# A change to a kernel

A Trainium2 kernel in raw Bass. Each change is traced through the code before it is run; then its result is given, and at the end why.

## The inputs

From the reference program:

~~~python
kernel_name = 'mk_gps_d2_gnn_r8_6b84e8'
~~~

The reference program's inputs, by name, type and shape:

~~~text
x: float32 [1250, 768]
src: int32 [20000]
dst: int32 [20000]
L0_gnn_W: float32 [64, 64]
L0_gnn_attn_l: float32 [1, 12, 64]
L0_gnn_attn_r: float32 [1, 12, 64]
L0_gnn_W_res: float32 [64, 64]
L0_mix_w_qkv: float32 [768, 2304]
L0_mix_w_proj: float32 [768, 768]
L0_mix_b_proj: float32 [768]
L0_ffn_router_w: float32 [8, 768]
L0_ffn_router_b: float32 [8]
L0_ffn_expert_w: float32 [8, 768, 768]
L0_ffn_expert_b: float32 [8, 768]
L1_gnn_W1: float32 [768, 768]
L1_gnn_b1: float32 [768]
L1_gnn_W2: float32 [768, 768]
L1_gnn_b2: float32 [768]
L1_mix_w_qkv: float32 [768, 2304]
L1_mix_w_proj: float32 [768, 768]
L1_mix_b_proj: float32 [768]
L1_ffn_Wg: float32 [8, 768]
L1_ffn_bg: float32 [8]
L1_ffn_W1: float32 [8, 768, 384]
L1_ffn_b1: float32 [8, 384]
L1_ffn_W2: float32 [8, 384, 768]
L1_ffn_b2: float32 [8, 768]
~~~

## The kernel

This version passes the check below. Parts that the changes do not touch are left out, as marked.

~~~python
import concourse.bass as bass
from concourse import mybir
F32 = mybir.dt.float32
FR = mybir.dt.float32r
BF16 = mybir.dt.bfloat16
F16 = mybir.dt.float16
I32 = mybir.dt.int32
U32 = mybir.dt.uint32
ALU = mybir.AluOpType
ACT = mybir.ActivationFunctionType
AX = mybir.AxisListType
P = 128
N = 1250
NT, T = 10, 125
C = 768
KC = C // P
E = 20000
ET = E // T
H, D = 12, 64
NP = H // 2
DW = D + 1
AR = 44
RCH = [(0, 313), (313, 313), (626, 312), (938, 312)]
NE = 8
FH = 384
KT = NT * 2
ET_MAX = (2 * N + NE * (P - 1)) // P
ET_MAX += ET_MAX % 2
ETC = ET_MAX + 2
CH = [(0, 418), (418, 416), (834, 416)]
XNB = 3
LN_AT = {L: L * NT for L in range(4)}
PA = 112
XGROUPS = [(0, 2), (2, 6), (6, 10)]
HC = C // 2
LN_EPS = 1e-5
SLOPE = 0.2
TINY = 1e-37
LOWEST = -3e38
ROUND_P = float(3 << 29)
MAGIC = float(3 << 22)
WD = 50
NW = N // WD
KW = WD * NT
WB = 4
SLOTS = 3
TURNS = -(-ET // SLOTS)
TBITS = 1024
ETP = TURNS * SLOTS
WSLOTS = 6
DEN_AT = {3: (1, 3), 7: (5, 7), 9: (9,)}
RSLOTS = 3
DCH = [(0, 4), (4, 4), (8, 2)]
UNITS = [(c, p) for c in range(len(DCH)) for p in range(NP)]
LATE = DCH[-1][0]
LN1_IN = {(c + 1) * NP + 1 + i: DCH[c][0] + i for c in range(len(DCH) - 1) for i in range(DCH[c][1])}
LR_AT = 384
LG_AT = 64
RG = 4
DMAX = 4 * T
QC = [(o, 250) for o in range(0, N, 250)]
YB = {1: 4}
class Jobs:
    def __init__(self):
        self.owner, self.at = [], {}
    def add(self, name, owners):
        self.at[name] = len(self.owner)
        self.owner += owners
    def filled(self, m):
        return sum(o is not None for o in self.owner[:m + 1])
    def emptied(self, who, m):
        return sum(o == who for o in self.owner[:m + 1])
def plan_jobs():
# ... lines 74 to 131 left out
def graph_transformer(nc, xn_d, y_d, x, src, dst, gW, gWT, gWresT, attnT, w0, wp0, bp0, rwT, rb, ewT, eb,
                      W1, b1c, W2, b2, w1, wp1, bp1, fgT, fbg, fW1, fb1, fW2, fb2, out):
    J = plan_jobs()
    cursor = [(nc.sbuf_base + 63) // 32 * 32]
    def sb(name, shape, dt=F32):
        n = 1
        for s in shape[1:]:
            n *= s
        n *= 2 if dt in (BF16, F16) else 4
        t = nc.alloc_sbuf_tensor_at(name, shape, dt, offset=cursor[0])
        cursor[0] += (n + 31) // 32 * 32
        return t[:]
    PS = nc.alloc_psum_tensor("PS", [P, 8, 512], F32)[:]
    X = sb("X", [T, NT, C])
    xt_base = cursor[0]
    XT = sb("XT", [P, KC, N])
    at_base = cursor[0]
    AT = sb("AT", [T, NT, N], FR)
    ident = sb("ident", [P, P])
    ones = sb("ones", [P, P])
    onesr = sb("onesr", [P, P], FR)
    pick = sb("pick", [P, 2])
    stats = sb("stats", [T, NT, 12])
    mv = sb("mv", [T, NT, 2])
    std = sb("std", [T, NT])
    rstd = sb("rstd", [T, NT])
    gt_base = cursor[0]
    U = sb("U", [T, NT, H])
    P2 = sb("P2", [T, NT, H])
    pref = sb("pref", [T, NE])
    pcol = sb("pcol", [P, 1])
    k128 = sb("k128", [T, 32])
    tq = sb("tq", [T, NT])
    io128 = sb("io128", [T, P], BF16)
    before = sb("before", [T, T], BF16)
    onesb = sb("onesb", [T, T], BF16)
    runs = sb("runs", [T, NE, NT])
    tqk = sb("tqk", [T, KT])
    IDXA = sb("IDXA", [T, KT], U32)
    GW = sb("GW", [T, 2, NT])
    RWA = sb("RWA", [P, 2 * KC * NE + P // RG - NE])
    RWS = RWA[:, 0:2 * KC * NE].rearrange("p (n k e) -> p n k e", n=2, k=KC)
    fold = sb("fold", [P, NE])
    RBI = sb("RBI", [T, 2, NE])
    LG = sb("LG", [T, NT, NE])
    DT = sb("DT", [T, NT])
    base = cursor[0]
    top = nc.sbuf_usable_end // 32 * 32
    cursor[0] = top - XNB * C * 4
    XN = sb("XN", [T, XNB, C])
    cursor[0] = top - XNB * C * 4
    ARW = sb("ARW", [AR, N])
    cursor[0] = top - XNB * C * 4
# ... lines 185 to 190 left out
    cursor[0] = top - XNB * C * 4 - 8192
    EI = sb("EI", [80, 4, T], I32)
    EF = sb("EF", [80, 4, T])
    ES = sb("ES", [T, 2, ETP])
    SBL = sb("SBL", [T, ETP])
# ... lines 196 to 200 left out
    assert cursor[0] <= top - XNB * C * 4
    cursor[0] = base
    WS = sb("WS", [P, 2, KC * C])
    small = cursor[0]
    VR = sb("VR", [T, NT, NP, 2, D + 1])
    KVB = sb("KVB", [P, NP, P + 2])
    TK = sb("TK", [T, 2, HC])
    assert cursor[0] <= top - XNB * C * 4 - 8192, cursor[0]
    cursor[0] = small
    QT = sb("QT", [P, KC, N])
    cursor[0] = at_base
    KR = sb("KR", [T, NT, C])
    TQ = sb("TQ", [P, 2, 2, 418])
    BB = sb("BB", [T, C])
    LO = sb("LO", [T, 3, C])
    LD = sb("LD", [T, 2, 2 * 3 * 2])
    assert cursor[0] <= at_base + NT * N * 4
    cursor[0] = base
    RBS1 = sb("RB_1", [T, 2, DMAX])
    cursor[0] = base
    cursor[0] = base + 5024
    OHK = sb("OHK", [T, SLOTS, KW], BF16)
    OHS = sb("OHS", [T, SLOTS, P], BF16)
    zeros = sb("zeros", [T, P], BF16)
    assert cursor[0] <= base + 5024 + 4 * 2 * DMAX * 4
    cursor[0] = rb_base = base + 5024 + 4 * 2 * DMAX * 4 + 2 * DMAX * 4 + 4 * P * 4 + 64
    RBS = [sb("RB_0", [T, 2, DMAX])]
    F = sb("F", [T, NT, H, DW])
    ut_base = cursor[0]
    UT = sb("UT", [P, 2, 2, DMAX])
    LR = {1: sb("LR1", [P, 2, T])}
    assert cursor[0] <= top - XNB * C * 4 - 8192 - 4512, cursor[0]
    cursor[0] = top - XNB * C * 4 - 8192 - 4512
    WBD = sb("WBD", [P, 2 * P])
    attn_sb = sb("attn_sb", [D, 2 * H])
    vv = sb("vv", [P, 2 * H])
    iok = sb("iok", [T, KW], F16)
    gidx = sb("gidx", [80, 2, NW])
    gidx_i = sb("gidx_i", [80, 2, NW], I32)
    tidx = sb("tidx", [80, 2])
    tidx_i = sb("tidx_i", [80, 2], I32)
    mnx = sb("mnx", [80, 2, 2])
    hit = sb("hit", [80, 2, 2, NW])
    rng = sb("rng", [2 * NW, 1])
    span = sb("span", [1, 8, NW])
    table = sb("table", [1, 3, NW], I32)
    assert cursor[0] <= top - XNB * C * 4 - 8192
    cursor[0] = base + 5024
    WRA = sb("WRA", [T, 4, 2, DMAX])
    RBS += [RBS1, sb("RB_2", [T, 2, DMAX])]
    N1 = sb("N1", [T, 4, P])
    RDN = sb("RDN", [T, 4, 2])
    assert cursor[0] <= rb_base, (cursor[0], rb_base)
    cursor[0] = top - XNB * C * 4 - 8192
    WRB = sb("WRB", [T, WSLOTS - 4, 2, DMAX])
    assert cursor[0] <= top - XNB * C * 4
    WR = [WRA[:, i] for i in range(4)] + [WRB[:, i] for i in range(WSLOTS - 4)]
    cursor[0] = small
    RS = sb("RS", [T, 10, NT, NE])
    R1 = sb("R1", [T, 8, NT])
    SEL = sb("SEL", [T, NE, NT], BF16)
    SUMS = sb("SUMS", [T, NE, NT], BF16)
    CG = sb("CG", [T, NE, NT])
    EB4 = sb("EB4", [T, 4, NE])
    POS = sb("POS", [T, NT, 2])
    TB = sb("TB", [T, 2, KT])
    TL = sb("TL", [T, KT])
    OHR = sb("OHR", [T, KT, P], BF16)
    ot_base = cursor[0]
    LR[2] = sb("LR2", [P, 2, T])
    cursor[0] = ot_base
    OT = sb("OT", [T, KT, ETC])
    TV = sb("TV", [T, KT, 2, ETC], BF16)
    TOKF = sb("TOKF", [P, ETC])
    DROW = sb("DROW", [1, N])
    TOK = sb("TOK", [P, ETC])
    XE = sb("XE", [1, ETC, NE])
    XT1 = sb("XT1", [1, 4, ETC])
    TAB = sb("TAB", [1, 3, ETC], I32)
    IDXF = sb("IDXF", [P, 2])
    IDX = sb("IDX", [P, 2], U32)
    eb_base = cursor[0]
    SX = sb("SX", [P, 2], U32)
    GPB = sb("GPB", [T, 3, 2, NT], BF16)
    GR = sb("GR", [T, 2, NT])
    TVG = sb("TVG", [T, KT, 4, ETC], BF16)
    GTE = sb("GTE", [P, ETC])
    SIDX = sb("SIDX", [P, ETC])
    cursor[0] = eb_base
    EBB1 = sb("EBB1", [P, NE, C])
    assert cursor[0] <= top - XNB * C * 4
    cursor[0] = xt_base
    XG = sb("XG", [P, 2, C])
    XGT = sb("XGT", [P, 2, KC, P])
    YS = sb("YS", [P, 2, C])
    assert cursor[0] <= at_base
    cursor[0] = at_base
    BH = sb("BH", [P, NE, FH])
    HR = sb("HR", [P, 2, FH])
    HT = sb("HT", [P, FH // P, P])
    EBB3 = sb("EBB3", [P, NE, C])
    assert cursor[0] <= at_base + NT * N * 4
    cursor[0] = small
    QK = sb("QK", [P, KC, N])
    K2 = sb("K2", [P, 2, 418])
    JK = sb("JK", [P, 2, 418])
# ... lines 307 to 309 left out
    cursor[0] = yg_base
    BB1 = sb("BB1", [T, 2, C])
    assert cursor[0] <= top - XNB * C * 4
    cursor[0] = gt_base
    SQQ = sb("SQQ", [P, 2, KC, len(QC)])
    SQK = sb("SQK", [P, 2, KC, 3])
    S4 = sb("S4", [P, 4, KC])
    SC = sb("SC", [P, 6, KC])
    assert cursor[0] <= gt_base + NT * 2 * H * 4
    EBB = {1: EBB1, 3: EBB3}
    cursor[0] = base + KC * C * 4
    HH = sb("HH", [T, 2, NT, C], FR)
    hf_base = cursor[0]
    assert hf_base >= yg_base + 2 * C * 4
    HF = sb("HF", [T, 2, HC])
    ta_base = cursor[0]
    LR[3] = sb("LR3", [P, 2, T])
    cursor[0] = ta_base
    TA = sb("TA", [P, 2, 418])
    B1C = sb("B1C", [P, KC])
    assert cursor[0] <= top - 5024, cursor[0]
    cursor[0] = hf_base
    DG = sb("DG", [T, NT, T])
    assert cursor[0] <= top - XNB * C * 4
    cursor[0] = top - 5024
    DB = sb("DB", [P, N])
# ... lines 336 to 357 left out
    tn_filled, tn_emptied, lr_filled, lr_emptied, lg_filled, lg_emptied, dg_ready = (sem(s) for s in (
        "tn_filled", "tn_emptied", "lr_filled", "lr_emptied", "lg_filled", "lg_emptied", "dg_ready"))
# ... lines 360 to 379 left out
    def bank(m):
        return PS[:, m % 8, :]
    def xn_stores(L, b):
        return 32 * (len(range(b, NT, XNB)) * (1 if L == 1 else 2))
    block_ctx = nc.Block()
    block = block_ctx.__enter__()
    R_ROWS = -(-H * N // C)
    TRR = [(t, q) for t in range(NT) for q in range(2)]
# ... lines 388 to 393 left out
    def arrived(u):
        return 16 * sum(copies[v] for v in range(u + 1) if slot_of[v] == slot_of[u])
# ... lines 396 to 400 left out
    def _(sp):
        def x_group(g):
            t0, t1 = XGROUPS[g]
            xs = x[t0 * T:t1 * T, :].rearrange("(t p) c -> p t c", p=T)
            sp.dma_start(X[0:PA, t0:t1, :], xs[0:PA]).then_inc(x_in[g], 16)
            sp.dma_start(X[PA:T, t0:t1, :], xs[PA:T]).then_inc(x_in[g], 16)
# ... lines 407 to 421 left out
        def unit_left(u):
            sp.wait_ge(pe_filled, J.filled(used[u]))
        def expert_loads(L, u0, u1):
            sp.wait_ge(tab_ready, 1 if L == 1 else 2)
            for e in range(2, NE + (1 if L == 1 else 0)):
                first = nc.sync.value_load(TAB[0:1, 1, e - 1:e], min_val=0, max_val=ET_MAX)
                sp.wait_ge(y_filled[L], first + 1)
                load(u0 + e)
# ... lines 430 to 446 left out
        for n, (w, b) in enumerate(((rwT, rb), (fgT, fbg))):
            sp.dma_start(RWS[:, n], w.rearrange("(k p) e -> p k e", p=P)).then_inc(small_in, 16)
            sp.dma_start(RBI[:, n], b.partition_broadcast(T)).then_inc(small_in, 16)
        spare = 2 * N // P * P
        sp.dma_start(y_d[spare:, :], x[0:ET_MAX * P - spare, :]).then_inc(y_cleared, 16)
# ... lines 452 to 454 left out
        for u, (c, p) in enumerate(UNITS):
# ... lines 456 to 458 left out
            sp.dma_start(RBS[u % RSLOTS][:, :, 0:nt * T],
                         rows_d[2 * p:2 * p + 2, t0 * T:(t0 + nt) * T].partition_broadcast(T)).then_inc(rb_in[u % RSLOTS], 16)
        sp.wait_ge(fin_dve, len(UNITS))
        load(U_EW)
# ... lines 463 to 493 left out
    def _(pool):
        nc.gpsimd.memset(ident, 0.0).then_inc(pool_step, 1)
        pool.wait_ge(pool_step, 1)
        nc.gpsimd.affine_select(out=ident, in_=ident, compare_op=ALU.not_equal, fill=1.0, base=0,
                                pattern=[[-1, P]], channel_multiplier=1).then_inc(consts, 1)
        nc.gpsimd.iota(pref_i, pattern=[[-1, NE]], base=NE, channel_multiplier=0).then_inc(consts, 1)
        nc.gpsimd.iota(pcol_i, pattern=[[1, 1]], base=0, channel_multiplier=1).then_inc(consts, 1)
        nc.gpsimd.iota(k128_i, pattern=[[P, 32]], base=0, channel_multiplier=0).then_inc(consts, 1)
        nc.gpsimd.iota(tq_i, pattern=[[1, NT]], base=0, channel_multiplier=0).then_inc(consts, 1)
        nc.gpsimd.iota(io128_i, pattern=[[1, P]], base=0, channel_multiplier=0).then_inc(consts, 1)
        nc.gpsimd.iota(gidx_i, pattern=[[WD, 2], [WD, NW]], base=0, channel_multiplier=0).then_inc(consts, 1)
        nc.gpsimd.iota(tidx_i, pattern=[[80, 2]], base=0, channel_multiplier=1).then_inc(consts, 1)
        nc.gpsimd.iota(iok_i, pattern=[[1, KW]], base=0, channel_multiplier=0).then_inc(consts, 1)
        pool.wait_ge(w_ready, 2 * NT * len(UNITS))
        for t in range(NT):
            d = AT[:, t, t * T:(t + 1) * T]
            nc.gpsimd.tensor_tensor(d, d.bitcast(F32), ident[0:T, 0:T], ALU.add).then_inc(loops, 1)
        def gather(L, n, b):
            tok = TOK[:, bass.ds(n, 1)]
            nc.gpsimd.tensor_tensor(IDXF[:, b:b + 1], tok, ones[:, 0:1], ALU.mult)
            pool.drain()
            nc.gpsimd.tensor_copy(IDX[:, b:b + 1], IDXF[:, b:b + 1])
            pool.drain()
            fetch(L, b)
        def fetch(L, b):
            nc.gpsimd.indirect_dma_start(out=XG[:, b, :], out_offset=None, in_=xn_d,
                                         in_offset=bass.IndirectOffsetOnAxis(ap=IDX[:, b:b + 1], axis=0)
                                         ).then_inc(xg_in[L][b], 16)
        def first_gathers(L, k):
            for b in range(XNB):
                pool.wait_ge(xn_out[b], xn_stores(L, b))
            pool.wait_ge(tok_ready, k)
            for a in range(2):
                fetch(L, a)
            pool.wait_ge(tab_ready, k)
# ... lines 529 to 549 left out
        def add_rows(n, a, landed):
            pool.wait_ge(ys_ready, n + 1)
            for b, count in landed:
                pool.wait_ge(ys_out[3][b], count * 16)
            nc.gpsimd.sem_inc(pool_step, 1)
            nc.gpsimd.indirect_dma_start(out=y_d, out_offset=bass.IndirectOffsetOnAxis(ap=SX[:, a:a + 1], axis=0),
                                         in_=YS[:, a, :], in_offset=None, compute_op=ALU.add).then_inc(ys_out[3][a], 16)
        def gather3(k, b):
            pool.wait_ge(idx_ready, k)
            nc.gpsimd.sem_inc(pool_step, 1)
            fetch(3, b)
# ... lines 561 to 587 left out
    def _(pe):
        def begin(m):
            for k in range(m - 8, -1, -1):
                if k % 8 == m % 8 and J.owner[k]:
                    pe.wait_ge(act_emptied if J.owner[k] == "act" else dve_emptied, J.emptied(J.owner[k], k))
                    break
            return bank(m)
        def transpose_tile(L, t, m):
            pe.wait_ge(xn_ready, L * NT + t + 1)
            for b in range(2):
                ps = begin(m + b)
                for k in range(3):
                    last = nc.tensor.transpose(ps[:, k * T:(k + 1) * T],
                                               XN[:, t % XNB, (3 * b + k) * P:(3 * b + k + 1) * P], ident[0:T, 0:T])
                last.then_inc(pe_filled, 1)
        def weights(u):
            pe.wait_ge(w_in[slot_of[u]], arrived(u))
            return W3[slot_of[u]]
        def rows(m0, lhsT, w, t, halves=2, last_inc=None):
            for b in range(halves):
                ps = begin(m0 + b)
                for k in range(KC):
                    last = nc.tensor.matmul(ps[0:T, 0:HC], lhsT[:, k, t * T:(t + 1) * T], w[:, k, b * HC:(b + 1) * HC],
                                            start=(k == 0), stop=(k == KC - 1))
                last.then_inc(pe_filled, 1)
        def columns(m0, w, rhs):
            for q in range(KC):
                for c, (o, n) in enumerate(CH):
                    ps = begin(m0 + 3 * q + c)
                    for k in range(KC):
                        last = nc.tensor.matmul(ps[:, 0:n], w[:, k, q * P:(q + 1) * P], rhs[:, k, o:o + n],
                                                start=(k == 0), stop=(k == KC - 1))
                    last.then_inc(pe_filled, 1)
        pe.wait_ge(consts, 1)
        transpose_tile(0, 0, J.at["lnt0_0"])
        for t in range(NT):
# ... lines 624 to 642 left out
            if t == 2:
                pe.wait_ge(ranged, 2)
                ps = begin(J.at["rng"])
                nc.tensor.transpose(ps[0:1, 0:2 * NW], rng, ident[0:2 * NW, 0:2 * NW]).then_inc(pe_filled, 1)
                pe.wait_ge(gw_in, 48)
                ps = begin(J.at["attn_vec"])
                nc.tensor.matmul(ps[:, 0:2 * H], wide, attn_sb, start=True, stop=True).then_inc(pe_filled, 1)
        pe.wait_ge(vz_ready, 1)
        for b in range(2):
# ... lines 652 to 669 left out
        ps = begin(J.at["att_max"])
        nc.tensor.matmul(ps[:, 0:1], sel44, gmax[:, 4:5], start=True, stop=True).then_inc(pe_filled, 1)
        w = weights(2)
        pe.wait_ge(table_ready, 1)
        turns_of = {}
        for q in range(KC):
# ... lines 676 to 683 left out
            if q == 1:
                pe.wait_ge(arw_ready, 1)
                ps = begin(J.at["att_cols"])
                for k in range(NT):
                    last = nc.tensor.transpose(ps[0:T, k * H:(k + 1) * H], ARW[0:H, k * T:(k + 1) * T], ident[0:H, 0:H])
                last.then_inc(pe_filled, 1)
        pe.wait_ge(dve_emptied, J.emptied("dve", J.at[f"q0_{KC - 1}"] + 2))
        def linear(t):
            for b in range(2):
                ps = begin(J.at[f"lin{t}"] + b)
                for p in range(3):
                    last = nc.tensor.matmul(ps[0:T, p * (P + 2):(p + 1) * (P + 2)], QT[:, 3 * b + p, t * T:(t + 1) * T],
                                            KVB[:, 3 * b + p, :], start=True, stop=True)
                last.then_inc(pe_filled, 1)
        def turned_rows(t):
            for b in range(2):
                ps = begin(J.at[f"lint{t}"] + b)
                pe.wait_ge(lo_ready, 2 * t + b + 1)
                for k in range(3):
                    last = nc.tensor.transpose(ps[:, k * T:(k + 1) * T], LO[:, t % 3, (3 * b + k) * P:(3 * b + k + 1) * P],
                                               ident[0:T, 0:T])
                last.then_inc(pe_filled, 1)
        def projected(t):
            pe.wait_ge(act_emptied, J.emptied("act", J.at[f"lint{t}"] + 1))
            rows(J.at[f"proj0_{t}"], QT, w, t)
# ... lines 709 to 723 left out
        def turn_round(r):
            t, q = TRR[r]
            if r >= 2:
                pe.wait_ge(tr_emptied, r - 1)
            ps = PS[0:T, 6 + r % 2, :]
            for k in range(3):
                last = nc.tensor.matmul(ps[:, k * P:(k + 1) * P], XT[:, 3 * q + k, t * T:(t + 1) * T], WBD[:, 0:P],
                                        start=True, stop=True)
            last.then_inc(tr_filled, 1)
        formed_r = nc.tensor.alloc_register("formed_r")
        nc.tensor.reg_mov(formed_r, 0)
        for w in range(NW):
            ps = PS[:, w % WB, 0:KW]
            def counted(first):
                formed = nc.tensor.snap(formed_r, min_val=0, max_val=2 * SLOTS * TURNS * NW)
                for k in range(SLOTS):
                    pe.wait_ge(oh_ready, formed + 2 * k + 2)
                    nc.tensor.matmul(ps, OHS[:, k, :], OHK[:, k, :], start=(first and k == 0), stop=True,
                                     skip_group_check=True).then_inc(oh_free, 1)
                nc.tensor.reg_alu(formed_r, formed_r, 2 * SLOTS, ALU.add)
            if w < len(TRR):
                turn_round(w)
            if w >= WB:
                pe.wait_ge(at_ready, w - WB + 1)
            counted(True)
            with nc.tensor.Fori(1, turns_of[w]):
                counted(False)
            nc.tensor.matmul(ps[:, 0:16], zeros, zeros[:, 0:16], start=False, stop=True,
                             skip_group_check=True).then_inc(acc_done, 1)
        pe.wait_ge(tr_emptied, len(TRR))
        pe.wait_ge(f_ready, 1)
        def turned_unit(u):
            c, p = UNITS[u]
            t0, nt = DCH[c]
            if u:
                pe.wait_ge(fin_dve, u)
            for i in range(nt):
                t = t0 + i
                nc.tensor.matmul(PS[0:T, 6, i * P:(i + 1) * P], XT[:, p, t * T:(t + 1) * T], WBD[:, P:], start=True, stop=True)
            pe.wait_ge(ut_ready, 2 * u + 2)
            for i in range(nt):
                nc.tensor.matmul(PS[0:T, 5, 2 * i:2 * i + 2], UT[:, u % 2, 1, i * T:(i + 1) * T], pick, start=True, stop=True)
            for i in range(nt):
                last = nc.tensor.transpose(PS[0:T, 4, i * P:(i + 1) * P], UT[:, u % 2, 0, i * T:(i + 1) * T], ident)
            last.then_inc(fin_pe, 1)
        pe.wait_ge(small_in, 64)
        def turned_half(t, b):
            if b == 0:
                pe.wait_ge(xn_ready, LN_AT[1] + t + 1)
                if 0 < t < LATE:
                    pe.wait_ge(lr_emptied, t)
            elif t < LATE:
                pe.wait_ge(tn_emptied, 2 * t + 1)
            ps = PS[:, 7 if t < LATE else 2 * (t - LATE) + b, :]
            for k in range(3):
                last = nc.tensor.transpose(ps[:, k * T:(k + 1) * T],
                                           XN[:, t % XNB, (3 * b + k) * P:(3 * b + k + 1) * P], ident[0:T, 0:T])
            last.then_inc(tn_filled, 1)
        def logit_rows(n, ps, t):
            for k in range(KC):
                g = k % RG
                last = nc.tensor.matmul(ps[g * (P // RG):(g + 1) * (P // RG), :], RWA[:, (n * KC + k) * NE:(n * KC + k) * NE + P // RG],
                                        XT[:, k, t * T:(t + 1) * T], start=(k < RG), stop=(k + RG >= KC),
                                        tile_position=(0, g * (P // RG)))
            return last
        def logit_rows1(t):
            pe.wait_ge(tn_emptied, 2 * t + 2)
            if 0 < t <= LATE:
                pe.wait_ge(lr_emptied, t)
            ps = PS[:, 6, 0:T] if t > LATE else PS[:, 7, LR_AT:LR_AT + T]
            logit_rows(0, ps, t).then_inc(lr_filled, 1)
        def logits1(t):
            pe.wait_ge(lr_emptied, t + 1)
            nc.tensor.matmul(PS[0:T, 4 if t > LATE else 5, LG_AT + t * NE:LG_AT + (t + 1) * NE], LR[1 if t < LATE else 2][:, t % 2, :], fold, start=True,
                             stop=True).then_inc(lg_filled, 1)
        for u, (c, p) in enumerate(UNITS):
            n = DCH[c][1] * T
            for s in range(NT):
                k = u * NT + s
                num, den = PS[:, 2 * (u % 2), 0:n], PS[:, 2 * (u % 2) + 1, 0:n]
                if s == 0 and u >= 2:
                    pe.wait_ge(ut_ready, 2 * (u - 2) + 1)
                pe.wait_ge(w_ready, 2 * k + 2)
                for j in range(2):
                    last = nc.tensor.matmul(num[j * D:(j + 1) * D], F[:, s, 2 * p + j, 0:D], WR[k % WSLOTS][:, j, 0:n],
                                            start=(s == 0), stop=(s == NT - 1), tile_position=(0, j * D))
                if s == NT - 1:
                    last.then_inc(acc_full, 1)
                if s == 3 and u >= 2:
# ... lines 813 to 831 left out
        turned_unit(len(UNITS) - 1)
        for t in range(LATE, NT):
            for b in range(2):
                turned_half(t, b)
        for t in range(LATE, NT):
            logit_rows1(t)
        for t in range(LATE, NT):
            logits1(t)
        pe.wait_ge(lg_emptied, NT)
        def route(L):
            k = 1 if L == 1 else 2
            pe.wait_ge(sel_ready, k)
            ps = begin(J.at[f"rank{L}"])
            n = NT * NE
            nc.tensor.matmul(ps[0:T, 0:n], before, SEL.rearrange("p e t -> p (e t)"), start=True, stop=False)
            nc.tensor.matmul(ps[0:T, 0:n], onesb, SUMS.rearrange("p e t -> p (e t)"), start=False, stop=True)
            nc.tensor.matmul(ps[0:T, n:n + NE], onesb, SUMS[:, :, NT - 1], start=True, stop=True).then_inc(pe_filled, 1)
            ps = begin(J.at[f"tokens{L}"])
            pe.wait_ge(tv_ready, k)
# ... lines 851 to 858 left out
        def turn(L, n, a, wait_in, copied=None):
# ... lines 860 to 868 left out
            for k in range(KC):
                last = nc.tensor.transpose(PS[:, b0 + k // 3, (k % 3) * P:(k % 3 + 1) * P], XG[:, a, k * P:(k + 1) * P], ident)
            last.then_inc(turned_n[L], 1)
        def weights_of(L, n, u0):
            e = nc.tensor.value_load(TAB[0:1, 0, bass.ds(n, 1)], min_val=0, max_val=NE - 1)
            c = copies[u0]
            pe.wait_ge(w_in[0], (e // 2) * (16 * c) + arrived(u0))
            pe.wait_ge(w_in[1], ((e + 1) // 2) * (16 * c) + (arrived(u0 + 1) - 16 * c))
            return e % 2
# ... lines 878 to 881 left out
        def expert0(n, a, free=None):
            slot = weights_of(1, n, U_EW)
            pe.wait_ge(xgt_ready[1], n + 2)
            pe.wait_ge(y_free[1], n + 1 if free is None else free)
            for b in range(2):
                for k in range(KC):
                    last = nc.tensor.matmul(PS[:, 4 + 2 * a + b, 0:HC], XGT[:, a, k, :],
                                            WS[:, bass.ds(slot, 1), k * C + b * HC:k * C + (b + 1) * HC].rearrange("p a b -> p (a b)"),
                                            start=(k == 0), stop=(k == KC - 1))
            last.then_inc(y_filled[1], 1)
# ... lines 892 to 960 left out
        for t in range(NT + 4):
# ... lines 962 to 976 left out
            if t >= 4:
                pe.wait_ge(act_emptied, J.emptied("act", J.at[f"lr3_{t - 4}"]))
                ps = begin(J.at[f"lg3_{t - 4}"])
                nc.tensor.matmul(ps[0:T, 0:NE], LR[3][:, t % 2, :], fold, start=True, stop=True).then_inc(pe_filled, 1)
        route(3)
        pe.wait_ge(tab_ready, 2)
        turns3 = nc.tensor.value_load(TAB[0:1, 2, 0:1], min_val=1, max_val=ET_MAX // 2 - 1)
        over3 = nc.tensor.value_load(TAB[0:1, 2, 1:2], min_val=1, max_val=2)
        FC = FH // P
        def hidden(n, a, copied=None, free=None):
            slot = weights_of(3, n, U_FF)
            pe.wait_ge(xgt_ready[3], n + 2 if copied is None else copied)
            if not isinstance(n, int):
                pe.wait_ge(hid_summed[3], n if free is None else free)
            for k in range(KC):
                last = nc.tensor.matmul(PS[:, 2 + a, 0:FH], XGT[:, a, k, :],
                                        WS[:, bass.ds(slot, 1), k * FH:(k + 1) * FH].rearrange("p a b -> p (a b)"),
                                        start=(k == 0), stop=(k == KC - 1))
            last.then_inc(hid_filled[3], 1)
        def turn_hidden(n, a):
            pe.wait_ge(hid_ready[3], n + 1)
            pe.wait_ge(ht_ready[3], n + 1)
            for k in range(FC):
                last = nc.tensor.transpose(PS[:, 4, k * P:(k + 1) * P], HR[:, a, k * P:(k + 1) * P], ident)
            last.then_inc(ht_filled[3], 1)
        def expert1(n, a):
            e = nc.tensor.value_load(TAB[0:1, 0, bass.ds(n, 1)], min_val=0, max_val=NE - 1)
            slot = e % 2
            pe.wait_ge(ht_ready[3], n + 2)
            pe.wait_ge(y_free[3], n + 1)
            for b in range(2):
                for k in range(FC):
                    o = KC * FH + k * C + b * HC
                    last = nc.tensor.matmul(PS[:, 5 + b, 0:HC], HT[:, k, :],
                                            WS[:, bass.ds(slot, 1), o:o + HC].rearrange("p a b -> p (a b)"),
                                            start=(k == 0), stop=(k == FC - 1))
            last.then_inc(y_filled[3], 1)
# ... lines 1014 to 1037 left out
    def _(act):
        def full(m):
            act.wait_ge(pe_filled, J.filled(m))
            return bank(m)
        def root(L, t):
            act.wait_ge(ln_var, LN_AT[L] + t + 1)
            nc.scalar.activation(std[:, t:t + 1], std[:, t:t + 1], ACT.Sqrt).then_inc(ln_std, 1)
        def turned_tile(L, t):
            for b in range(2):
                ps = full(J.at[f"lnt{L}_{t}"] + b)
                nc.scalar.activation(XT[:, 3 * b:3 * b + 3, t * T:(t + 1) * T],
                                     ps[:, 0:3 * T].rearrange("p (k n) -> p k n", k=3), ACT.Copy).then_inc(act_emptied, 1)
        def lower_exp(tmp, ps, m_sem):
            nc.scalar.activation(tmp, ps, ACT.Relu, scale=-1.0)
            nc.scalar.drain()
            nc.scalar.activation(tmp, tmp, ACT.Exp, scale=-1.0).then_inc(m_sem, 1)
# ... lines 1054 to 1095 left out
        def empty_round(r):
            t, q = TRR[r]
            act.wait_ge(tr_filled, r + 1)
            for k in range(6):
                h = 6 * q + k
                nc.scalar.activation(F[:, t, h, 0:D], PS[0:T, 6 + r % 2, k * D:(k + 1) * D], ACT.Copy, scale=P2[:, t, h:h + 1])
            nc.scalar.drain().then_inc(tr_emptied, 1)
# ... lines 1103 to 1110 left out
        def keep_rows(L, t):
            b = t % XNB
            act.wait_ge(xn_ready, L * NT + t + 1)
            act.dma_start(xn_d[t * T:t * T + PA, :], XN[0:PA, b, :]).then_inc(xn_out[b], 16)
            act.dma_start(xn_d[t * T + PA:(t + 1) * T, :], XN[PA:T, b, :]).then_inc(xn_out[b], 16)
        def empty_half(t, b):
            act.wait_ge(tn_filled, 2 * t + b + 1)
            ps = PS[:, 7 if t < LATE else 2 * (t - LATE) + b, :]
            nc.scalar.activation(XT[:, 3 * b:3 * b + 3, t * T:(t + 1) * T],
                                 ps[:, 0:3 * T].rearrange("p (k n) -> p k n", k=3), ACT.Copy).then_inc(tn_emptied, 1)
        def empty_rows(t):
            act.wait_ge(lr_filled, t + 1)
            ps = PS[:, 6, 0:T] if t > LATE else PS[:, 7, LR_AT:LR_AT + T]
            nc.scalar.activation(LR[1 if t < LATE else 2][:, t % 2, :], ps, ACT.Copy).then_inc(lr_emptied, 1)
        for u, (c, p) in enumerate(UNITS):
            nt = DCH[c][1]
# ... lines 1127 to 1160 left out
        def route(k):
            act.wait_ge(gexp_in, k)
            nc.scalar.activation(RS[:, 1], RS[:, 0], ACT.Exp).then_inc(gexp_out, 1)
            act.wait_ge(gates_ready, k)
            nc.scalar.activation(TV[:, :, 1, :], OT, ACT.Copy, scale=pcol[0:T, :]).then_inc(tv_ready, 1)
        def columns_of(L, n, a, turned=None, used=None):
            act.wait_ge(turned_n[L], n + 2 if turned is None else turned)
            b0 = 2 * a if L == 1 else 0
            if not isinstance(n, int):
                act.wait_ge(y_filled[L] if L == 1 else hid_filled[L], n if used is None else used)
            for b in range(2):
                nc.scalar.activation(XGT[:, a, 3 * b:3 * b + 3, :], PS[:, b0 + b, 0:3 * P].rearrange("p (k n) -> p k n", k=3),
                                     ACT.Copy)
            nc.scalar.drain().then_inc(xgt_ready[L], 1)
        def store(n, a):
            act.wait_ge(y_free[1], n + 3)
            act.dma_start(y_d[bass.ds(n * P, P), :], YS[:, a, :]).then_inc(ys_out[1][a], 16)
# ... lines 1178 to 1196 left out
        def q1_column(c, q):
            o, n = QC[c]
            ps = full(J.at[f"q1a_{c}"] + q if q < 3 else J.at[f"q1b_{c}"] + q - 3)
            nc.scalar.activation(QK[:, q, o:o + n], ps[:, 0:n], ACT.Copy, accum_out=SQQ[:, 0, q, c:c + 1])
            nc.scalar.activation(JK[:, q % 2, 0:n], ps[:, 0:n], ACT.Square, accum_out=SQQ[:, 1, q, c:c + 1])
            nc.scalar.drain().then_inc(act_emptied, 1)
# ... lines 1203 to 1234 left out
        def scaled_rows(name, k):
            for r in range(20):
                t, b = r // 2, r % 2
                ps = full(J.at[name] + r)
                if 20 * k + r >= 2:
                    act.wait_ge(hf_used, 20 * k + r - 1)
                nc.scalar.activation(HF[:, b, :], ps[0:T, 0:HC], ACT.Copy, scale=DT[:, t:t + 1]).then_inc(act_emptied, 1)
                nc.scalar.drain()
                nc.scalar.activation(HH[:, 0, t, b * HC:(b + 1) * HC], HF[:, b, :], ACT.Copy).then_inc(hf_hi, 1)
# ... lines 1244 to 1252 left out
        for t in range(NT + 1):
# ... lines 1254 to 1258 left out
            for n in ([t - 2] if 2 <= t < NT else [NT - 2, NT - 1] if t == NT else []):
                ps = full(J.at[f"lr3_{n}"])
                nc.scalar.activation(LR[3][:, n % 2, :], ps[:, 0:T], ACT.Copy).then_inc(act_emptied, 1)
        route(2)
        act.wait_ge(tab_ready, 2)
# ... lines 1264 to 1268 left out
        def gelu(n, a):
            act.wait_ge(hid_summed[3], n + 2)
            nc.scalar.activation(HR[:, a, :], HR[:, a, :], ACT.Gelu).then_inc(hid_ready[3], 1)
        def hidden_columns(n):
            act.wait_ge(ht_filled[3], n + 2)
            act.wait_ge(y_filled[3], n + 1)
            nc.scalar.activation(HT, PS[:, 4, 0:FH].rearrange("p (k n) -> p k n", k=FH // P), ACT.Copy).then_inc(ht_ready[3], 1)
# ... lines 1276 to 1293 left out
    def _(dve):
        def full(m):
            dve.wait_ge(pe_filled, J.filled(m))
            return bank(m)
        V = nc.vector
# ... lines 1299 to 1307 left out
        V.tensor_copy(tq, tq_i)
        V.tensor_copy(io128, io128_i)
        V.tensor_copy(iok, iok_i)
        V.tensor_copy(gidx, gidx_i)
        V.tensor_copy(tidx, tidx_i)
        V.drain()
        V.tensor_scalar(before, io128[:, 0:T], pcol[0:T, :], None, ALU.is_gt)
        V.drain()
        V.tensor_scalar(before, before, -1.0, None, ALU.add)
        V.tensor_copy(onesb, ones[0:T, 0:T])
        V.memset(runs[:, :, 1:], 1.0)
        V.memset(runs[:, :, 0:1], 0.0)
        for n in range(2):
            V.tensor_copy(tqk[:, n:KT:2], tq)
        V.tensor_copy(onesr, ones)
        V.tensor_tensor(pick, ident[:, 31:64:32], ident[:, 95:128:32], ALU.add)
        for g in range(RG):
            o = g * (P // RG)
            V.tensor_copy(fold[o:o + P // RG, :], ident[o:o + P // RG, o:o + NE])
        V.tensor_copy(sel44[:, 0:H], ident[0:H, 0:H])
        V.tensor_copy(sel44[:, 32:32 + H], ident[0:H, 0:H])
        V.memset(VR[:, :, :, :, D:], 1.0)
        V.memset(KVB, 0.0)
        def half_stats(t, b):
            V.bn_stats(stats[:, t, 6 * b:6 * b + 6], X[:, t, b * HC:(b + 1) * HC])
        def spread_of(L, t):
            for b in range(2):
                half_stats(t, b)
            V.drain()
            V.bn_aggr(mv[:, t, :], stats[:, t, :])
            V.drain()
            V.tensor_scalar(std[:, t:t + 1], mv[:, t, 1:2], LN_EPS, None, ALU.add).then_inc(ln_var, 1)
# ... lines 1340 to 1353 left out
        def x_arrived(t):
            for g, (t0, t1) in enumerate(XGROUPS):
                if t == t0:
                    dve.wait_ge(x_in[g], 32)
# ... lines 1358 to 1361 left out
        for t in range(NT):
# ... lines 1363 to 1369 left out
            if t == 1:
# ... lines 1371 to 1384 left out
                for a in range(2):
                    V.tensor_reduce(mnx[:, 0, a:a + 1], EF[:, 2 + a, :], AX.X, ALU.min)
                    V.tensor_reduce(mnx[:, 1, a:a + 1], EF[:, 2 + a, :], AX.X, ALU.max)
                V.drain()
                for a in range(2):
# ... lines 1390 to 1404 left out
            if t == 2:
                ps = full(J.at["spans"])
                V.tensor_reduce(rng, ps[0:2 * NW, 0:160], AX.X, ALU.max)
                V.drain().then_inc(ranged, 1)
                V.drain().then_inc(dve_emptied, 1)
# ... lines 1410 to 1444 left out
            for b in range(2):
# ... lines 1446 to 1448 left out
                V.scalar_tensor_tensor(out=KR[:, t, b * HC:(b + 1) * HC], in0=ps[0:T, 0:HC], scalar=0.0,
                                       in1=TK[:, n % 2, :], op0=ALU.max, op1=ALU.add).then_inc(dve_emptied, 1)
        for b in range(2):
            ps = full(J.at["att_rows"] + b)
# ... lines 1453 to 1456 left out
            V.drain().then_inc(dve_emptied, 1)
        V.tensor_reduce(gmax[:, 4:5], gmax[:, 0:4], AX.X, ALU.max)
        V.drain().then_inc(gmax_ready, 1)
        for p in range(NP):
# ... lines 1461 to 1469 left out
        V.tensor_scalar(ARW[0:H, :], ARW[0:H, :], gcol[0:H, :], None, ALU.subtract)
        V.tensor_scalar(ARW[32:32 + H, :], ARW[32:32 + H, :], gcol[32:32 + H, :], 0.0, ALU.add, ALU.max)
        V.drain().then_inc(arw_ready, 1)
        window = {}
        for r in range(18):
# ... lines 1475 to 1480 left out
            V.scalar_tensor_tensor(out=QT[:, r // 3, o:o + n], in0=ps[:, 0:n], scalar=0.0, in1=TQ[:, r % 4 // 2, r % 2, 0:n],
                                   op0=ALU.max, op1=ALU.add).then_inc(dve_emptied, 1)
            for w in range(r, NW, 18):
                window[w] = nc.vector.value_load(table[0:1, 2, w:w + 1], min_val=2 * TBITS, max_val=(TURNS + 1) * TBITS - 1)
        V.drain()
        def normal_rows(t):
            for b in range(2):
                ps = full(J.at[f"lin{t}"] + b)[0:T, 0:3 * (P + 2)].rearrange("p (k n) -> p k n", k=3)
                ld = LD[:, t % 2, 6 * b:6 * b + 6].rearrange("p (k r) -> p k r", k=3)
                V.reciprocal(ld, ps[:, :, P:])
                V.drain()
                if b == 0 and t >= 3:
                    dve.wait_ge(pe_filled, J.filled(J.at[f"lint{t - 3}"] + 1))
                V.tensor_tensor(LO[:, t % 3, b * HC:(b + 1) * HC].rearrange("p (k r d) -> p k r d", k=3, r=2),
                                ps[:, :, 0:P].rearrange("p k (r d) -> p k r d", r=2),
                                ld.unsqueeze(3).to_broadcast([T, 3, 2, D]), ALU.mult).then_inc(lo_ready, 1)
                V.drain().then_inc(dve_emptied, 1)
        def add_tile(name, t):
            for b in range(2):
                ps = full(J.at[name] + b)
                xs = X[:, t, b * HC:(b + 1) * HC]
                V.tensor_tensor(xs, ps[0:T, 0:HC], xs, ALU.add).then_inc(dve_emptied, 1)
        def add_rows(name, n=20):
            for r in range(n):
                t, b = r // 2, r % 2
                ps = full(J.at[name] + r)
                xs = X[:, t, b * HC:(b + 1) * HC]
                V.tensor_tensor(xs, ps[0:T, 0:HC], xs, ALU.add).then_inc(dve_emptied, 1)
# ... lines 1509 to 1531 left out
                                          "a window's first tile is at most ETP less the tiles of its turns")
                for k in range(SLOTS):
                    dve.wait_ge(oh_free, done + k + 1)
                    V.tensor_scalar(OHS[:, k, :], io128, ES[:, 0, bass.ds(tile + k, 1)], None,
                                    ALU.is_equal).then_inc(oh_ready, 1)
                    V.tensor_scalar(OHK[:, k, :], iok, ES[:, 1, bass.ds(tile + k, 1)], -float(KW * w), ALU.subtract,
                                    ALU.is_equal).then_inc(oh_ready, 1)
                nc.vector.reg_alu(tile_r, tile_r, SLOTS, ALU.add)
                nc.vector.reg_alu(done_r, done_r, SLOTS, ALU.add)
        dve.wait_ge(at_ready, NW)
        dve.wait_ge(tr_emptied, len(TRR))
        def denominators(u):
            nt = DCH[UNITS[u][0]][1]
            dve.wait_ge(fin_pe, u + 1)
            rdn = RDN[:, 0:nt, :].rearrange("p t j -> p (t j)")
            V.tensor_scalar(rdn, PS[0:T, 5, 0:2 * nt], TINY, None, ALU.max)
            V.drain()
            V.reciprocal(rdn, rdn)
            V.drain().then_inc(rdn_ready, 1)
        def add_unit(u):
            c, p = UNITS[u]
            t0, nt = DCH[c]
            dve.wait_ge(n1_ready, u + 1)
            z = N1[:, 0:nt, :]
            V.tensor_tensor(z, z, PS[0:T, 6, 0:nt * P].rearrange("p (t c) -> p t c", t=nt), ALU.add)
            V.drain()
            xs = X[:, t0:t0 + nt, p * P:(p + 1) * P]
            V.scalar_tensor_tensor(out=xs, in0=z, scalar=0.0, in1=xs, op0=ALU.max, op1=ALU.add).then_inc(fin_dve, 1)
        dve.wait_ge(small_in, 64)
        def bias_logits(t):
            dve.wait_ge(lg_filled, t + 1)
            V.tensor_tensor(LG[:, t, :], PS[0:T, 4 if t > LATE else 5, LG_AT + t * NE:LG_AT + (t + 1) * NE], RBI[:, 0, :],
                            ALU.add).then_inc(lg_emptied, 1)
        for u, (c, p) in enumerate(UNITS):
            t0, nt = DCH[c]
            dve.wait_ge(rb_in[u % RSLOTS], 16 * (u // RSLOTS + 1))
            for s in range(NT):
                k = u * NT + s
                if k >= WSLOTS:
                    uu, ss = divmod(k - WSLOTS, NT)
                    if ss >= NT - 2:
                        dve.wait_ge(acc_full, 2 * uu + 2)
                    else:
                        dve.wait_ge(w_left, (NT // 2 - 1) * uu + ss // 2 + 1)
                for j in range(2):
                    h = 2 * p + j
                    V.scalar_tensor_tensor(out=WR[k % WSLOTS][:, j, 0:nt * T], in0=RBS[u % RSLOTS][:, j, 0:nt * T],
                                           scalar=U[:, s, h:h + 1], in1=AT[:, s, t0 * T:(t0 + nt) * T].bitcast(F32),
                                           op0=ALU.max, op1=ALU.mult).then_inc(w_ready, 1)
                if u in LN1_IN and s == 1:
                    V.drain()
# ... lines 1583 to 1585 left out
                if u == len(UNITS) - 1 and s == 1:
                    for t in range(LATE, NT):
                        half_stats(t, 0)
                if u and s == 6:
# ... lines 1590 to 1596 left out
        V.drain()
        for t in range(LATE, NT):
            half_stats(t, 1)
        V.drain()
        for t in range(LATE, NT):
            V.bn_aggr(mv[:, t, :], stats[:, t, :])
        V.drain()
        for t in range(LATE, NT):
            V.tensor_scalar(std[:, t:t + 1], mv[:, t, 1:2], LN_EPS, None, ALU.add).then_inc(ln_var, 1)
        for t in range(LATE, NT):
            normal(1, t)
        for t in range(LATE, NT):
            bias_logits(t)
        V.drain().then_inc(stage_done, 1)
        def route(L, k, normalised):
# ... lines 1612 to 1616 left out
            def step(ins):
                V.drain()
            V.memset(EB4[:, 3, :], 0.0)
            V.memset(XT1, 0.0)
            left = LG
            for n in range(2):
                step(V.tensor_reduce(r(n), left, AX.X, ALU.max))
                step(V.tensor_tensor(g(3), left, spread(r(n)), ALU.is_equal))
                step(V.tensor_tensor(g(4), g(3), prefb, ALU.mult))
                step(V.tensor_reduce(r(5), g(4), AX.X, ALU.max))
                step(V.tensor_tensor(picks[:, n], prefb, spread(r(5)), ALU.is_equal))
                if n == 0:
                    left = g(7)
                    step(V.scalar_tensor_tensor(out=left, in0=picks[:, 0], scalar=LOWEST, in1=LG, op0=ALU.mult, op1=ALU.add))
            step(V.tensor_tensor(SEL.rearrange("p e t -> p t e"), picks[:, 0], picks[:, 1], ALU.add))
            V.tensor_tensor_scan(out=SUMS.rearrange("p e t -> p (e t)"), data0=runs.rearrange("p e t -> p (e t)"),
                                 data1=SEL.rearrange("p e t -> p (e t)"), initial=0.0, op0=ALU.mult, op1=ALU.add)
            V.drain().then_inc(sel_ready, 1)
            V.tensor_tensor(g(0), LG, spread(r(0)), ALU.subtract)
            V.drain().then_inc(gexp_in, 1)
            ps = full(J.at[f"rank{L}"])
# ... lines 1638 to 1640 left out
            step(V.tensor_reduce(EB4[:, 0, :], CG, AX.X, ALU.add))
            step(V.tensor_scalar(EB4[:, 0, :], EB4[:, 0, :], 1.0, float(P), ALU.max, ALU.mult))
            step(V.tensor_tensor_scan(out=EB4[:, 1, :], data0=EB4[:, 0, :], data1=EB4[:, 3, :], initial=0.0, op0=ALU.add, op1=ALU.add))
            step(V.tensor_tensor(EB4[:, 2, :], EB4[:, 1, :], EB4[:, 0, :], ALU.subtract))
# ... lines 1645 to 1706 left out
        def weighted(t, n):
            q = 2 * t + n
            dve.wait_ge(yg_in[q % YB[1]], 16 * (q // YB[1] + 1))
            V.scalar_tensor_tensor(out=X[:, t, :], in0=YG1[:, q % YB[1], :], scalar=GW[:, n, t:t + 1], in1=X[:, t, :],
                                   op0=ALU.mult, op1=ALU.add).then_inc(yg_used, 1)
# ... lines 1712 to 1753 left out
        V.scalar_tensor_tensor(out=SC[:, 4], in0=SC[:, 2], scalar=float(N), in1=SC[:, 3], op0=ALU.mult, op1=ALU.add)
# ... lines 1755 to 1776 left out
        def low_parts(k):
            for r in range(20):
                t, b = r // 2, r % 2
                dve.wait_ge(hf_hi, 20 * k + r + 1)
                V.tensor_tensor(HH[:, 1, t, b * HC:(b + 1) * HC], HF[:, b, :],
                                HH[:, 0, t, b * HC:(b + 1) * HC].bitcast(F32), ALU.subtract).then_inc(hf_used, 1)
# ... lines 1783 to 1790 left out
        for t in range(NT + 1):
# ... lines 1792 to 1803 left out
            for n in ([t - 4] if 4 <= t < NT else list(range(NT - 4, NT)) if t == NT else []):
                ps = full(J.at[f"lg3_{n}"])
                V.tensor_tensor(LG[:, n, :], ps[0:T, 0:NE], RBI[:, 1, :], ALU.add).then_inc(dve_emptied, 1)
        V.drain()
        route(3, 2, False)
# ... lines 1809 to 1829 left out
        def hidden_bias(n, a, turned=None):
            dve.wait_ge(hid_filled[3], n + 2)
            if not isinstance(n, int) or n > 0:
                dve.wait_ge(ht_filled[3], n if turned is None else turned)
            e = nc.vector.value_load(TAB[0:1, 0, bass.ds(n, 1)], min_val=0, max_val=NE - 1)
            V.tensor_tensor(HR[:, a, :], PS[:, 2 + a, 0:FH], BH[:, bass.ds(e, 1), :].rearrange("p a b -> p (a b)"),
                            ALU.add).then_inc(hid_summed[3], 1)
        def row_index(m, b, turned):
            dve.wait_ge(turned_n[3], turned)
            V.tensor_copy(IDX[:, b:b + 1], TOK[:, bass.ds(m, 1)]).then_inc(idx_ready, 1)
# ... lines 1840 to 1849 left out
        V.scalar_tensor_tensor(out=SIDX, in0=SIDX, scalar=TOKF[:, 0:1], in1=TOK, op0=ALU.mult, op1=ALU.add)
# ... lines 1851 to 1874 left out
def kernel(x, src, dst, L0_gnn_W, L0_gnn_attn_l, L0_gnn_attn_r, L0_gnn_W_res, L0_mix_w_qkv, L0_mix_w_proj,
# ... lines 1876 to 1892 left out
    for name, a in given:
        a = _np.ascontiguousarray(a)
        arrays[f"in_{name}"] = a
        args[name] = nc.dram_tensor(f"in_{name}", a.shape, mybir.dt.from_np(a.dtype), kind="ExternalInput").ap()
    out = nc.dram_tensor("out_x", (N, C), F32, kind="ExternalOutput").ap()
    xn_d = nc.dram_tensor("xn_rows", (N, C), F32).ap()
    y_d = nc.dram_tensor("expert_rows", (ET_MAX * P, C), F32).ap()
# ... lines 1900 to 1903 left out
~~~

## The check

Each version is built for the chip and then run in the instruction-level simulator with its race detector on. The run must end, and the outputs must be finite and agree with the reference within bounds. A version can fail by a data race, a semaphore race, a deadlock, NaN or inf, wrong values, a read of memory that it has not written, or a refusal by the build. The simulator fills memory that was never written with NaN and refuses most reads of bytes that still belong to an earlier tile.

## Change 1, to the kernel above

~~~diff
--- before.py
+++ after.py
@@ -55,7 +55,7 @@
 LATE = DCH[-1][0]
 LN1_IN = {(c + 1) * NP + 1 + i: DCH[c][0] + i for c in range(len(DCH) - 1) for i in range(DCH[c][1])}
 LR_AT = 384
-LG_AT = 64
+LG_AT = 3 * T + 1
 RG = 4
 DMAX = 4 * T
 QC = [(o, 250) for o in range(0, N, 250)]
@@ -150,7 +150,6 @@
     ident = sb("ident", [P, P])
     ones = sb("ones", [P, P])
     onesr = sb("onesr", [P, P], FR)
-    pick = sb("pick", [P, 2])
     stats = sb("stats", [T, NT, 12])
     mv = sb("mv", [T, NT, 2])
     std = sb("std", [T, NT])
@@ -223,7 +222,7 @@
     OHS = sb("OHS", [T, SLOTS, P], BF16)
     zeros = sb("zeros", [T, P], BF16)
     assert cursor[0] <= base + 5024 + 4 * 2 * DMAX * 4
-    cursor[0] = rb_base = base + 5024 + 4 * 2 * DMAX * 4 + 2 * DMAX * 4 + 4 * P * 4 + 64
+    cursor[0] = rb_base = base + 5024 + 4 * 2 * DMAX * 4 + 2 * DMAX * 4 + 4 * P * 4 + 64 + 32
     RBS = [sb("RB_0", [T, 2, DMAX])]
     F = sb("F", [T, NT, H, DW])
     ut_base = cursor[0]
@@ -250,6 +249,7 @@
     RBS += [RBS1, sb("RB_2", [T, 2, DMAX])]
     N1 = sb("N1", [T, 4, P])
     RDN = sb("RDN", [T, 4, 2])
+    RDP = sb("RDP", [T, 4, 2])
     assert cursor[0] <= rb_base, (cursor[0], rb_base)
     cursor[0] = top - XNB * C * 4 - 8192
     WRB = sb("WRB", [T, WSLOTS - 4, 2, DMAX])
@@ -762,7 +762,7 @@
                 nc.tensor.matmul(PS[0:T, 6, i * P:(i + 1) * P], XT[:, p, t * T:(t + 1) * T], WBD[:, P:], start=True, stop=True)
             pe.wait_ge(ut_ready, 2 * u + 2)
             for i in range(nt):
-                nc.tensor.matmul(PS[0:T, 5, 2 * i:2 * i + 2], UT[:, u % 2, 1, i * T:(i + 1) * T], pick, start=True, stop=True)
+                nc.tensor.transpose(PS[0:T, 5, i * P:(i + 1) * P], UT[:, u % 2, 1, i * T:(i + 1) * T], ident)
             for i in range(nt):
                 last = nc.tensor.transpose(PS[0:T, 4, i * P:(i + 1) * P], UT[:, u % 2, 0, i * T:(i + 1) * T], ident)
             last.then_inc(fin_pe, 1)
@@ -771,7 +771,7 @@
             if b == 0:
                 pe.wait_ge(xn_ready, LN_AT[1] + t + 1)
                 if 0 < t < LATE:
-                    pe.wait_ge(lr_emptied, t)
+                    pe.wait_ge(lg_emptied, t)
             elif t < LATE:
                 pe.wait_ge(tn_emptied, 2 * t + 1)
             ps = PS[:, 7 if t < LATE else 2 * (t - LATE) + b, :]
@@ -794,7 +794,7 @@
             logit_rows(0, ps, t).then_inc(lr_filled, 1)
         def logits1(t):
             pe.wait_ge(lr_emptied, t + 1)
-            nc.tensor.matmul(PS[0:T, 4 if t > LATE else 5, LG_AT + t * NE:LG_AT + (t + 1) * NE], LR[1 if t < LATE else 2][:, t % 2, :], fold, start=True,
+            nc.tensor.matmul(PS[0:T, 7 if t < LATE else t - LATE + 4, LG_AT:LG_AT + NE], LR[1 if t < LATE else 2][:, t % 2, :], fold, start=True,
                              stop=True).then_inc(lg_filled, 1)
         for u, (c, p) in enumerate(UNITS):
             n = DCH[c][1] * T
@@ -1320,7 +1320,6 @@
         for n in range(2):
             V.tensor_copy(tqk[:, n:KT:2], tq)
         V.tensor_copy(onesr, ones)
-        V.tensor_tensor(pick, ident[:, 31:64:32], ident[:, 95:128:32], ALU.add)
         for g in range(RG):
             o = g * (P // RG)
             V.tensor_copy(fold[o:o + P // RG, :], ident[o:o + P // RG, o:o + NE])
@@ -1544,7 +1543,10 @@
             nt = DCH[UNITS[u][0]][1]
             dve.wait_ge(fin_pe, u + 1)
             rdn = RDN[:, 0:nt, :].rearrange("p t j -> p (t j)")
-            V.tensor_scalar(rdn, PS[0:T, 5, 0:2 * nt], TINY, None, ALU.max)
+            parts = PS[0:T, 5, 0:nt * P].rearrange("p (t v j c) -> p v t j c", t=nt, v=2, j=2)[:, :, :, :, P // RG - 1]
+            V.tensor_scalar(RDP[:, 0:nt, :], parts[:, 0], TINY, None, ALU.max)
+            V.drain()
+            V.tensor_tensor(RDN[:, 0:nt, :], parts[:, 1], RDP[:, 0:nt, :], ALU.add)
             V.drain()
             V.reciprocal(rdn, rdn)
             V.drain().then_inc(rdn_ready, 1)
@@ -1560,7 +1562,7 @@
         dve.wait_ge(small_in, 64)
         def bias_logits(t):
             dve.wait_ge(lg_filled, t + 1)
-            V.tensor_tensor(LG[:, t, :], PS[0:T, 4 if t > LATE else 5, LG_AT + t * NE:LG_AT + (t + 1) * NE], RBI[:, 0, :],
+            V.tensor_tensor(LG[:, t, :], PS[0:T, 7 if t < LATE else t - LATE + 4, LG_AT:LG_AT + NE], RBI[:, 0, :],
                             ALU.add).then_inc(lg_emptied, 1)
         for u, (c, p) in enumerate(UNITS):
             t0, nt = DCH[c]
~~~

### Trace

1. The diff, hunk by hunk.
 - `LG_AT` goes from 64 to 3*125+1 = 376.
 - `pick` (SBUF [P,2], 32 bytes) and the instruction that builds it are removed.
 - `rb_base` moves up 32 bytes relative to `base`; `RDP` [T,4,2] is added after `RDN`.
 - `turned_unit`: bank 5 receives full transposes of `UT[:, u%2, 1]` in place of the `pick` matmuls.
 - `turned_half`: the wait on `lr_emptied >= t` becomes `lg_emptied >= t` for 0<t<8.
 - `logits1` and `bias_logits`: bank 7 for t<8, bank 4 for t=8, bank 5 for t=9, columns 376:384.
 - `denominators`: a strided view of bank 5, a max into `RDP`, then an add into `RDN`.

2. Layout. Removing `pick` lowers `base` by 32 bytes, and +32 on `rb_base` puts `RB_0`, `F`, `UT` and `LR1` back at their former absolute addresses. From base+5024: `WRA` 4*2*500*4 = 16000, `RB_2` 4000, `N1` 2048, `RDN` 32, `RDP` 32, total 22112. The limit is 16000+4000+2048+96 = 22144, so the assert holds with 32 bytes spare. Everything is a multiple of 32.

3. Does the 32-byte relative shift create a new overlap? `OHK`/`OHS`/`zeros` take 3008+768+256 = 4032 bytes at base+5024, well under 16000. `RB_1` is 4000 bytes at `base`, below 5024. `F` starts at base+31168, still inside the range of `WS` (36864 bytes). The expert loads into `WS` follow `sp.wait_ge(fin_dve, len(UNITS))`. `LR2` at small+9760 = base+46624 lies over `F`, and it is first written by `empty_rows(8)`, after `logit_rows1(8)`, which PE issues after all units. No newly live pair appears in the printed lines.

4. Remaining names: every printed use of `pick` (allocation, build, matmul) is in the diff. The printed code names it nowhere else.

5. Transpose shape: `UT[:, u%2, 1, i*T:(i+1)*T]` is [128,125], `ident` is [128,128], the output is `PS[0:T, 5, i*P:(i+1)*P]` = [125,128]. With nt=4 the columns are 0..511, exactly 2048 bytes and one bank. All operands are fp32, and the bank 4 transposes beside it have the same form. Could rows of `UT` other than 31, 63, 95, 127 be unwritten? The old matmul contracted over all 128 rows, and a NaN times zero would have shown there, so those rows hold finite data.

6. Values. `ident[:, 31:64:32]` picks rows 31 and 63, and `ident[:, 95:128:32]` picks 95 and 127. The old outputs were row31+row95 for j=0 and row63+row127 for j=1. The new view splits 128 columns as v=2, j=2, c=32 and takes c=31: v=0 gives 31 and 63, v=1 gives 95 and 127. `parts[:,0]` and `parts[:,1]` are [T,nt,2] with steps 128 and 32. For nt=2, 256/(2*2*2) = 32 as well. The agreement is exact in position.

7. Is max(a,TINY)+b the same as max(a+b,TINY)? The parts are sums of attention weights, non-negative. With a=0 and b>0 the result is b plus 1e-37; with both zero it is TINY. The difference is far below any bound.

8. Vector legality: the `tensor_tensor` has one PSUM input (`parts[:,1]`) and one SBUF input (`RDP`), within the Trainium skill's PSUM page rule of at most one PSUM tensor input. `V.drain()` stands between the `RDP` write and its read, and between the `RDN` write and the reciprocal. ACT's read of `RDN` of unit u ends before `n1_ready`, then `fin_dve`, which `turned_unit(u+1)` awaits before the `fin_pe` that lets DVE rewrite it.

9. Bank 5 ordering. The PE write for unit u follows `fin_dve >= u`. On DVE, `add_unit(u-1)` waits for N1, which needs the reciprocals of `denominators(u-1)`. Thus both DVE reads of bank 5 in `denominators(u-1)` are over. For t<8 no logits remain in bank 5, so the full-width transposes overwrite nothing pending.

10. Bank 7 columns: halves use 0..374, logits 376..383, folded rows 384..508. They are disjoint. Accumulation bits: `logit_rows(t)` has finished all six matmuls before `logits1(t)` starts its own single matmul, so clearing the bits harms no open group.

11. Bank 7 engine overlap, t=0: halves 0 and 1 alternate with ACT by `tn_filled`/`tn_emptied`; `logit_rows1(0)` follows `tn_emptied >= 2`; `logits1(0)` follows `lr_emptied >= 1`, so ACT has left the bank. DVE reads after `lg_filled >= 1`. For t=1, `turned_half(1,0)` waits for `lg_emptied >= 1`, so that read is done. A middle tile, t=4, waits for 4. The last, t=7, waits for 7. The removed `lr_emptied` wait is implied, since each `logits1` waits for it.

12. Does `logit_rows1(8)`, which writes bank 7 at 384, collide with DVE's `bias_logits(7)`? It has no `lg_emptied` wait. However PE's `turned_half(8,0)` first waits for `xn_ready >= LN_AT[1]+9`, raised by `normal(1,8)`, which DVE issues after the unit loop and several drains; `bias_logits(7)` belongs to that loop, because the tail only calls 8 and 9. The read is ordered before the write.

13. Tail: `logits1(8)` writes bank 4 at 376 and `logits1(9)` bank 5 at 376. ACT's bank 4 read of unit 17 ended before `add_unit(17)`, which must precede `half_stats(8,1)` because it completes X. DVE's bank 5 read ended earlier still. `bias_logits(8)` reading bank 4 may overlap PE writing bank 5: different banks. Row 9's folded logits use bank 6, free after `add_unit(17)`.

14. Can the new `lg_emptied` wait deadlock? It needs `logits1(t-1)` ahead of `turned_half(t,0)` on PE, and `bias_logits(t-1)` reachable by DVE. The call sites (PE 813-831, DVE 1590-1596) are left out. What is printed: tile t-1 belongs to the preceding unit in `LN1_IN` (7..10, 13..16), and DVE can run six W slots ahead. At s=6 it needs only W slot 0 of the unit released, so a DVE read placed there would be reachable while PE is at an early-to-middle step. Nothing printed shows a cycle, though this stays the open point.

15. Weighing: no certain fault is found in space, values, legality or bank order. The riskiest new access is the DVE read of logits in bank 7, closed by `pe.wait_ge(lg_emptied, t)` and, for tile 7, by the `xn_ready` wait of tile 8. The residual risk is a cycle through the unprinted call sites. The forecast is a pass.

Verdict before the run: it passes the check (chance of passing: 83 in 100).

### Result

The version passed the check. It also gave the right result on a Trainium2 chip.

## Why change 1 passed

A near version failed with a data race:

~~~text
PsumBankConflict: PSUM bank conflict (core 0): DVE READ(PS) and the earlier PE WRITE(PS) both use PSUM bank 7, partitions 0-31, and nothing orders them: the earlier instruction is PE instruction #1555 and engine DVE is only synchronized with PE instructions through #1548.
Prior Instruction I-3780 :  PE Matmult out=[dt.float32@PS_set+3834:[[4096, 128], [1, 125]]] in=[dt.float32@ident_52_set:[[128, 125], [1, 125]], dt.float32@XN_77_set+1024:[[2304, 125], [1, 128]]] start_tensor_calc=True stop_tensor_calc=True is_transpose=True tile_size=(128, 128) tile_position=(0, 0)  update:S[tn_filled]++1
[cut]
~~~

From that version to this one:

~~~diff
--- before.py
+++ after.py
@@ -772,5 +772,5 @@
                 pe.wait_ge(xn_ready, LN_AT[1] + t + 1)
                 if 0 < t < LATE:
-                    pe.wait_ge(lr_emptied, t)
+                    pe.wait_ge(lg_emptied, t)
             elif t < LATE:
                 pe.wait_ge(tn_emptied, 2 * t + 1)
@@ -795,6 +795,4 @@
         def logits1(t):
             pe.wait_ge(lr_emptied, t + 1)
-            if 0 < t < LATE:
-                pe.wait_ge(lg_emptied, t)
             nc.tensor.matmul(PS[0:T, 7 if t < LATE else t - LATE + 4, LG_AT:LG_AT + NE], LR[1 if t < LATE else 2][:, t % 2, :], fold, start=True,
                              stop=True).then_inc(lg_filled, 1)
~~~

The transposes now fill all 512 columns of bank 5, so the logits for `t < LATE` move to bank 7. DVE's read in `bias_logits` thereby shares a bank with PE's `turned_half` transposes. The columns are disjoint (0 to 374 against 376 to 383), but that does not help: the Trainium skill's PSUM page says that engines collide by bank and quadrant, not by address. Order must come from a semaphore.

It comes from `pe.wait_ge(lg_emptied, t)` at the head of `turned_half(t, 0)`. DVE raises `lg_emptied` in `bias_logits(t - 1)`, so PE touches bank 7 only after that read. For tile 8, which uses bank 7 again in `logit_rows1`, the `xn_ready` wait does this.

The near version waited there for `lr_emptied` only, and for `lg_emptied` later, in `logits1`. Its message names a DVE read of bank 7 and a PE transpose that updates `tn_filled`. The offset 3834 is 7*512 + 250, the `k == 2` transpose of a half. The DVE instruction is not printed. It is likely `bias_logits` of the preceding tile, synchronized with PE only through #1548. In the kernel before the change the early logits were in bank 5, so `lr_emptied` was enough for bank 7.

The trace in hindsight. Step 11 decided it: it places the `lg_emptied` wait before the first transpose of each next tile and shows that the removed wait is implied. Step 12 covers tile 8, and step 10's columns recount correctly.

Step 14's "tile t-1 belongs to the preceding unit in `LN1_IN`" is true of the map's keys, though not always of consecutive unit numbers. `LN1_IN` maps units 7 to 10 to tiles 0 to 3 and units 13 to 16 to tiles 4 to 7, so for t=4 the earlier tile belongs to unit 10, the preceding key but three units before 13.

Step 14's doubt about a cycle rested on left-out call sites. The pass settles it in the simulator, and the correct chip run agrees. Steps 8, 12 and 13 also lean on left-out lines, for the `RDN` reader and the places of `bias_logits(7)` and `add_unit(17)`.

To carry over. When a small result moves into a PSUM bank that another engine refills, check that the first later write to any column of that bank, in the same quadrants, is ordered after the read, by the reader's semaphore or by a later one as `xn_ready` is here for tile 8, not just the next write to the same columns.
